# A change to a kernel

A Trainium2 kernel in raw Bass. Each change is traced through the code before it is run; then its result is given, and at the end why.

## The inputs

The reference program's inputs, by name, type and shape:

~~~text
r_dense_features: float32 [2048, 128]
ids: int32 [2048, 26]
tbl_0: float32 [1000, 128]
tbl_1: float32 [1000, 128]
tbl_2: float32 [1000, 128]
tbl_3: float32 [1000, 128]
tbl_4: float32 [1250, 128]
tbl_5: float32 [1250, 128]
tbl_6: float32 [125000, 128]
tbl_7: float32 [1000, 128]
tbl_8: float32 [1000, 128]
tbl_9: float32 [1000, 128]
tbl_10: float32 [1250, 128]
tbl_11: float32 [12500, 128]
tbl_12: float32 [1000, 128]
tbl_13: float32 [1000, 128]
tbl_14: float32 [1250, 128]
tbl_15: float32 [12500, 128]
tbl_16: float32 [1250, 128]
tbl_17: float32 [1000, 128]
tbl_18: float32 [1250, 128]
tbl_19: float32 [1000, 128]
tbl_20: float32 [1250, 128]
tbl_21: float32 [12500, 128]
tbl_22: float32 [1250, 128]
tbl_23: float32 [1000, 128]
tbl_24: float32 [1000, 128]
tbl_25: float32 [12500, 128]
W_top1: float32 [607, 512]
b_top1: float32 [512]
W_top2: float32 [512, 256]
b_top2: float32 [256]
W_top3: float32 [256, 1]
~~~

## The kernel

This version passes the check below.

~~~python
import concourse.bass as bass
from concourse import mybir
from contextlib import ExitStack
P = 128
D = 128
BATCH = 2048
TURNS = 8
SPAN = 2 * P
TABLES = 26
VECTORS = TABLES + 1
LOOKUP_TABLES = [0, 1, 2, 3, 7, 8, 9, 12, 13, 17]
LOOKUPS = len(LOOKUP_TABLES)
BLOCKS = 8
HOTS = 3
COUPLES = -(-LOOKUPS // 2)
BANK_LOADS = [len(range(n, COUPLES, 2)) for n in range(2)]
GATHER_TABLES = [t for t in range(TABLES) if t not in LOOKUP_TABLES]
GATHERS = len(GATHER_TABLES)
SLOT_VECTOR = [0] + [1 + t for t in GATHER_TABLES + LOOKUP_TABLES]
PACK = 4
PACKS = -(-GATHERS // PACK)
QUADS = 4
ROWS = P // QUADS
WIDE = 32
PAIRS, IN_BANK = 16, 8
PLACE_SAMPLE = [64 * (p // 64) + 32 * (p % 2) + p % 64 // 2 for p in range(P)]
HEIGHT = [2, 5, 8, 11, 14, 18, 20, 24, 26]
TRIPLES = len(HEIGHT)
OFFSET = [sum(HEIGHT[:t]) for t in range(TRIPLES)]
assert sum(HEIGHT) == P
COLS = 3
TERMS = COLS + 1
HIDDEN1, HIDDEN2 = 512, 256
CHUNKS1, CHUNKS2 = HIDDEN1 // P, HIDDEN2 // P
STEPS = CHUNKS1 + CHUNKS2 + 1
MID = LOOKUPS - 3
ITEMS = LOOKUPS + TERMS
RAW = 4
SPLIT_ORDER = list(range(RAW, LOOKUPS)) + list(range(RAW)) + list(range(LOOKUPS, ITEMS))
SPLIT_AT = [SPLIT_ORDER.index(n) for n in range(ITEMS)]
def build(nc, dense_t, gather_ids, lookup_ids, gather_tables, lookup_tables, w_terms, b1, w2, b2, w3, out):
    fp32, f32r, i32 = mybir.dt.float32, mybir.dt.float32r, mybir.dt.int32
    ACT = mybir.ActivationFunctionType
    ALU = mybir.AluOpType
    with ExitStack() as ctx:
        def sbuf(name, shape, dtype=fp32, stack=ctx):
            return stack.enter_context(nc.sbuf_tensor(name, shape, dtype))
        def psum(name, shape):
            return ctx.enter_context(nc.psum_tensor(name, shape, fp32))
        def sem(name):
            return ctx.enter_context(nc.semaphore(name))
        w1_high = sbuf("w1_high", [P, TERMS, HIDDEN1], f32r)
        with ExitStack() as early:
            raw_w = sbuf("raw_w", [P, TERMS + 1, HIDDEN1], stack=early)
        w1_low = sbuf("w1_low", [P, TERMS, HIDDEN1], f32r)
        h1 = sbuf("h1", [P, CHUNKS1, SPAN])
        terms_high = sbuf("terms_high", [P, 2, TERMS, P], f32r)
        terms_low = sbuf("terms_low", [P, 2, TERMS, P], f32r)
        h2 = sbuf("h2", [P, CHUNKS2, SPAN])
        gsb = sbuf("gsb", [P, VECTORS, P])
        idx = sbuf("idx", [P, 2 * TURNS, GATHERS], i32)
        ids = [sbuf(f"ids{n}", [P, 2, SPAN], i32) for n in range(2)]
        rows = [sbuf(f"rows{b}", [P, GATHERS, D]) for b in range(2)]
        vecT = sbuf("vecT", [P, SPAN, WIDE])
        terms = sbuf("terms", [P, 2, TERMS, P])
        y = sbuf("y", [1, SPAN])
        w2s = sbuf("w2s", [P, CHUNKS1, HIDDEN2])
        w3s = sbuf("w3s", [P, CHUNKS2])
        b1s = sbuf("b1s", [P, CHUNKS1])
        b2s = sbuf("b2s", [P, CHUNKS2])
        ident = sbuf("ident", [P, P])
        table_high = [sbuf(f"table_high{t}", [P, BLOCKS, D], f32r) for t in range(LOOKUPS)]
        with ExitStack() as early:
            raw_table = [sbuf(f"raw_table{t}", [P, BLOCKS, D], stack=early) for t in range(LOOKUPS)]
        table_low = [sbuf(f"table_low{t}", [P, BLOCKS, D], f32r) for t in range(LOOKUPS)]
        onehot = [sbuf(f"onehot{n}", [P, BLOCKS, SPAN], f32r) for n in range(HOTS)]
        row_number = sbuf("row_number", [P, BLOCKS])
        psI = [psum(f"psI{n}", [P, 2, SPAN]) for n in range(2)]
        psT = psum("psT", [P, 2, 512])
        psG = psum("psG", [P, 2, 512])
        psM = psum("psM", [P, 2, 512])
        idx_in = sem("idx_in")
        ids_in = [sem(f"ids_in{n}") for n in range(2)]
        dense_in = sem("dense_in")
        gathered = [[sem(f"gathered{b}_{k}") for k in range(PACKS)] for b in range(2)]
        constants_in = sem("constants_in")
        rest_zeroed = sem("rest_zeroed")
        item_in = [sem(f"item_in{n}") for n in range(ITEMS)]
        ident_zeroed = sem("ident_zeroed")
        ident_ready = sem("ident_ready")
        row_number_ready = sem("row_number_ready")
        w_dense_ready = sem("w_dense_ready")
        item_high = sem("item_high")
        raw_in_bank = sem("raw_in_bank")
        item_low = sem("item_low")
        ids_spread = [sem(f"ids_spread{n}") for n in range(2)]
        onehot_ready = sem("onehot_ready")
        looked_up = sem("looked_up")
        lookup_moved = sem("lookup_moved")
        dense_moved = sem("dense_moved")
        pack_ready = sem("pack_ready")
        scalar_packs = sem("scalar_packs")
        vector_packs = sem("vector_packs")
        gram_ready = sem("gram_ready")
        scalar_gram = sem("scalar_gram")
        vector_gram = sem("vector_gram")
        spread_in = [sem(f"spread_in{b}") for b in range(2)]
        high_ready = sem("high_ready")
        low_ready = sem("low_ready")
        mlp_ready = sem("mlp_ready")
        mlp_moved = sem("mlp_moved")
        y_stored = sem("y_stored")
        SPREAD = 16 * TRIPLES
        SP_TRIPLES = 5
        block = ctx.enter_context(nc.Block())
        def pack_slots(k):
            return min(PACK, GATHERS - k * PACK)
        V_PACKS = [[], list(range(1, PACKS, 2))]
        S_PACKS = [[k for k in range(PACKS) if k not in V_PACKS[b]] for b in range(2)]
        def pack_moved(turn, b, k):
            if k in V_PACKS[b]:
                each = [len(v) for v in V_PACKS]
                return vector_packs, turn * sum(each) + b * each[0] + V_PACKS[b].index(k) + 1
            each = [len(s) for s in S_PACKS]
            return scalar_packs, turn * sum(each) + b * each[0] + S_PACKS[b].index(k) + 1
        def pack_bank(b, k):
            return psT[:, k % 2, :] if b else psG[:, k % 2, :]
        def gram_banks(r):
            return psG if r else psT
        def item(n):
            if n < LOOKUPS:
                return raw_table[n][:, :, :], table_high[n][:, :, :], table_low[n][:, :, :]
            j = n - LOOKUPS
            return raw_w[:, j, :], w1_high[:, j, :], w1_low[:, j, :]
        def load_table(queue, n):
            queue.dma_start(raw_table[n][:, :, :].rearrange("p k d -> p (k d)"), lookup_tables[n])\
                 .then_inc(item_in[n], 16)
        def spread_triple(queue, b, t):
            flat = "p j s -> p (j s)"
            queue.dma_start(terms[OFFSET[t]:OFFSET[t] + HEIGHT[t], b, 0:COLS, :].rearrange(flat),
                            gsb[ROWS * b:ROWS * b + HEIGHT[t], COLS * t:COLS * (t + 1), :].rearrange(flat))\
                 .then_inc(spread_in[b], 16)
        @block.sync
        def _(sp):
            def load_ids(turn, q, first=False):
                if q >= 2 or not first:
                    sp.wait_ge(ids_spread[q % 2], turn * BANK_LOADS[q % 2] + q // 2)
                n = min(2, LOOKUPS - 2 * q)
                sp.dma_start(ids[q % 2][:, 0:n, :],
                             lookup_ids[turn:turn + 1, 2 * q:2 * q + n, :].to_broadcast([P, n, SPAN]))\
                  .then_inc(ids_in[q % 2], 16)
            def load_dense(turn):
                sp.dma_start(terms[:, :, COLS, :],
                             dense_t[:, turn * SPAN:(turn + 1) * SPAN].rearrange("d (b s) -> d b s", b=2))\
                  .then_inc(dense_in, 16)
            def spread(turn, b, triples=TRIPLES):
                sp.wait_ge(scalar_gram, turn * 4 + 2 * b + 2)
                sp.wait_ge(vector_gram, turn * 4 + 2 * b + 2)
                for t in range(triples):
                    spread_triple(sp, b, t)
            load_ids(0, 0, True)
            sp.dma_start(idx[:, :, :], gather_ids).then_inc(idx_in, 16)
            load_table(sp, 0)
            load_ids(0, 1, True)
            for n in range(2, 6):
                load_table(sp, n)
            load_ids(0, 2)
            load_table(sp, 6)
            load_table(sp, 7)
            load_ids(0, 3)
            load_table(sp, 8)
            load_table(sp, 9)
            load_dense(0)
            for j in range(TERMS):
                sp.dma_start(raw_w[:, j, :], w_terms[:, j, :]).then_inc(item_in[LOOKUPS + j], 16)
            sp.dma_start(raw_w[:, TERMS, :], w_terms[:, TERMS, :]).then_inc(item_in[ITEMS - 1], 16)
            load_ids(0, 4)
            sp.dma_start(w2s[:, :, :], w2.rearrange("(k p) n -> p k n", p=P)).then_inc(constants_in, 16)
            sp.dma_start(w3s[:, :], w3).then_inc(constants_in, 16)
            sp.dma_start(b1s[:, :], b1).then_inc(constants_in, 16)
            sp.dma_start(b2s[:, :], b2).then_inc(constants_in, 16)
            load_ids(1, 1)
            load_ids(1, 0)
            def ids_and_spreads(turn, more):
                if more:
                    load_ids(turn + 1, 0)
                    load_ids(turn + 1, 3)
                    load_ids(turn + 1, 2)
                spread(turn, 0)
                if more:
                    load_ids(turn + 1, 4)
                spread(turn, 1, TRIPLES if more else SP_TRIPLES)
            def one_turn(turn, more):
                if more:
                    load_ids(turn + 1, 1)
                sp.wait_ge(low_ready, turn * 2)
                load_dense(turn)
                ids_and_spreads(turn, more)
            load_ids(1, 3)
            load_ids(1, 2)
            spread(0, 0)
            load_ids(1, 4)
            spread(0, 1)
            for turn in range(1, TURNS):
                one_turn(turn, turn < TURNS - 1)
        @block.gpsimd
        def _(pool):
            pool.memset(ident[:, :], 0.0).then_inc(ident_zeroed, 1)
            pool.iota(row_number[:, :], pattern=[[1, BLOCKS]], base=0, channel_multiplier=BLOCKS,
                      allow_small_or_imprecise_dtypes=True)\
                .then_inc(row_number_ready, 1)
            pool.wait_ge(ident_zeroed, 1)
            pool.affine_select(out=ident[:, :], in_=ident[:, :], compare_op=ALU.not_equal, fill=1.0,
                               base=0, pattern=[[-1, P]], channel_multiplier=1).then_inc(ident_ready, 1)
            def split_weights():
                for n in range(LOOKUPS, ITEMS):
                    raw, high, low = item(n)
                    pool.wait_ge(item_high, SPLIT_AT[n] + 1)
                    pool.wait_ge(item_low, SPLIT_AT[n])
                    pool.tensor_tensor(low, raw, high.bitcast(fp32), ALU.subtract).then_inc(item_low, 1)
            pool.wait_ge(idx_in, 16)
            for turn in range(TURNS):
                if turn == 1:
                    pool.wait_ge(item_in[ITEMS - 1], 2 * 16)
                    pool.tensor_tensor(raw_w[:, COLS, :], raw_w[:, COLS, :], raw_w[:, TERMS, :], ALU.add)\
                        .then_inc(w_dense_ready, 1)
                for b in range(2):
                    for s, table in enumerate(gather_tables):
                        k = s // PACK
                        if (turn, b, s) == (1, 0, 3 * PACK):
                            split_weights()
                        if turn and s % PACK == 0:
                            pool.wait_ge(pack_ready, (turn - 1) * (2 * PACKS) + b * PACKS + k + 1)
                        pool.indirect_dma_start(
                            out=rows[b][:, s, :], out_offset=None, in_=table,
                            in_offset=bass.IndirectOffsetOnAxis(ap=idx[:, 2 * turn + b, s:s + 1], axis=0),
                        ).then_inc(gathered[b][k], 16)
        @block.tensor
        def _(pe):
            def look_up(turn, u, first=False):
                if u >= 2:
                    pe.wait_ge(lookup_moved, turn * LOOKUPS + u - 1)
                elif not first:
                    pe.wait_ge(scalar_gram, turn * 4 - 1)
                    pe.wait_ge(vector_gram, turn * 4 - 1)
                if first and u < RAW:
                    pe.wait_ge(item_in[u], 16)
                elif first:
                    pe.wait_ge(item_low, SPLIT_AT[u] + 1)
                pe.wait_ge(onehot_ready, turn * LOOKUPS + u + 1)
                o = psT[:, u % 2, 0:SPAN]
                for k in range(BLOCKS):
                    hot = onehot[u % HOTS][:, k, :]
                    if first and u < RAW:
                        last = pe.matmul(o, raw_table[u][:, k, :], hot.bitcast(fp32),
                                         start=k == 0, stop=k == BLOCKS - 1)
                        continue
                    pe.matmul(o, table_high[u][:, k, :], hot, start=k == 0, stop=False)
                    last = pe.matmul(o, table_low[u][:, k, :], hot, start=False, stop=k == BLOCKS - 1)
                last.then_inc(looked_up, 1)
            def transpose(turn, b, k, first=False):
                pe.wait_ge(gathered[b][k], (turn + 1) * (16 * pack_slots(k)))
                if k >= 2:
                    pe.wait_ge(*pack_moved(turn, b, k - 2))
                elif b == 1:
                    pe.wait_ge(scalar_gram, turn * 4 + 1)
                    pe.wait_ge(vector_gram, turn * 4 + 1)
                elif not first:
                    pe.wait_ge(scalar_gram, turn * 4)
                    pe.wait_ge(vector_gram, turn * 4)
                for s in range(pack_slots(k)):
                    last = pe.transpose(pack_bank(b, k)[:, s * P:(s + 1) * P], rows[b][:, k * PACK + s, :], ident[:, :])
                last.then_inc(pack_ready, 1)
            def gram_ready_to_go(turn, b):
                for k in range(max(0, PACKS - 3), PACKS):
                    pe.wait_ge(*pack_moved(turn, b, k))
                if b == 0:
                    pe.wait_ge(lookup_moved, turn * LOOKUPS + LOOKUPS)
                    pe.wait_ge(dense_moved, turn + 1)
                else:
                    pe.wait_ge(scalar_gram, turn * 4 + 2)
                    pe.wait_ge(vector_gram, turn * 4 + 2)
            def gram(b):
                for r in range(2):
                    for i in range(PAIRS):
                        h, g = divmod(i, IN_BANK)
                        for t in range(2):
                            at = b * P + 64 * t + 2 * (PAIRS * r + i)
                            last = pe.matmul(gram_banks(r)[64 * t:64 * t + 64, h, g * 2 * VECTORS:(g + 1) * 2 * VECTORS],
                                             vecT[:, at:at + 2, :].rearrange("d s v -> d (s v)"),
                                             vecT[:, at:at + 2, 0:VECTORS], start=True, stop=True)
                    last.then_inc(gram_ready, 1)
            def layer1(m, c):
                if c == 0:
                    pe.wait_ge(high_ready, m * 2 + 2)
                    pe.wait_ge(mlp_moved, m * STEPS)
                    pe.wait_ge(item_low, ITEMS)
                    pe.wait_ge(constants_in, 16 * 4)
                elif c >= 2:
                    pe.wait_ge(mlp_moved, m * STEPS + c - 1)
                w = slice(c * P, (c + 1) * P)
                o = psM[:, c % 2, 0:SPAN]
                for j in range(TERMS):
                    pe.matmul(o, w1_high[:, j, w], terms_high[:, :, j, :], start=j == 0, stop=False)
                    pe.matmul(o, w1_low[:, j, w], terms_high[:, :, j, :], start=False, stop=False)
                if c == 0:
                    pe.wait_ge(low_ready, m * 2 + 2)
                for j in range(TERMS):
                    last = pe.matmul(o, w1_high[:, j, w], terms_low[:, :, j, :], start=False, stop=j == TERMS - 1)
                last.then_inc(mlp_ready, 1)
            def layer2(m, c, chunks):
                pe.wait_ge(mlp_moved, m * STEPS + max(chunks[-1] + 1, CHUNKS1 - 1 + c))
                for k in chunks:
                    last = pe.matmul(psM[:, c % 2, 0:SPAN], w2s[:, k, c * P:(c + 1) * P], h1[:, k, :],
                                     start=k == 0, stop=k == CHUNKS1 - 1)
                if chunks[-1] == CHUNKS1 - 1:
                    last.then_inc(mlp_ready, 1)
            def layer3(m):
                for k in range(CHUNKS2):
                    pe.wait_ge(mlp_moved, m * STEPS + CHUNKS1 + k + 1)
                    last = pe.matmul(psM[0:1, 0, 0:SPAN], w3s[:, k:k + 1], h2[:, k, :],
                                     start=k == 0, stop=k == CHUNKS2 - 1)
                last.then_inc(mlp_ready, 1)
            pe.wait_ge(ident_ready, 1)
            def lookups_and_packs(turn, first=False):
                for u in range(MID):
                    look_up(turn, u, first)
                transpose(turn, 0, 0, first)
                transpose(turn, 0, 1, first)
                look_up(turn, MID, first)
                for k in range(2, PACKS):
                    transpose(turn, 0, k)
                for u in range(MID + 1, LOOKUPS):
                    look_up(turn, u, first)
            pe.wait_ge(rest_zeroed, 1)
            lookups_and_packs(0, True)
            gram_ready_to_go(0, 0)
            gram(0)
            for k in range(PACKS):
                transpose(0, 1, k)
            gram_ready_to_go(0, 1)
            gram(1)
            pe.wait_ge(item_low, LOOKUPS)
            FIRST, SECOND = range(CHUNKS1 // 2), range(CHUNKS1 // 2, CHUNKS1)
            with pe.Fori(1, TURNS) as turn:
                lookups_and_packs(turn)
                layer1(turn - 1, 0)
                gram_ready_to_go(turn, 0)
                gram(0)
                for c in range(1, CHUNKS1):
                    layer1(turn - 1, c)
                transpose(turn, 1, 0)
                transpose(turn, 1, 1)
                layer2(turn - 1, 0, FIRST)
                for k in range(2, PACKS):
                    transpose(turn, 1, k)
                layer2(turn - 1, 0, SECOND)
                layer2(turn - 1, 1, range(CHUNKS1))
                gram_ready_to_go(turn, 1)
                gram(1)
                layer3(turn - 1)
            last_turn = TURNS - 1
            for c in range(CHUNKS1):
                layer1(last_turn, c)
            pe.wait_ge(mlp_moved, last_turn * STEPS + CHUNKS1)
            for c in range(CHUNKS2):
                layer2(last_turn, c, range(CHUNKS1))
            layer3(last_turn)
        def move_gram(move, b, r, q):
            at = ROWS * q + PAIRS * r
            y = q % 2 * VECTORS
            return move(gsb[ROWS * b:ROWS * b + VECTORS, :, at:at + PAIRS].rearrange("f v (h g) -> f v h g", h=2),
                        gram_banks(r)[ROWS * q:ROWS * q + VECTORS, :, 0:IN_BANK * 2 * VECTORS]
                        .rearrange("f h (g w) -> f w h g", w=2 * VECTORS)[:, y:y + VECTORS, :, :])
        def pack_places(b, k):
            n = pack_slots(k)
            return (vecT[:, b * P:(b + 1) * P, 1 + k * PACK:1 + k * PACK + n],
                    pack_bank(b, k)[:, 0:n * P].rearrange("d (s p) -> d p s", s=n))
        @block.vector
        def _(dve):
            def make_onehot(turn, u, first=False):
                n = u // 2 % 2
                dve.wait_ge(ids_spread[n], turn * BANK_LOADS[n] + u // 4 + 1)
                if u >= HOTS:
                    dve.wait_ge(looked_up, turn * LOOKUPS + u - HOTS + 1)
                elif not first:
                    dve.wait_ge(looked_up, turn * LOOKUPS - ((LOOKUPS - 1 - u) % HOTS))
                dve.tensor_tensor(onehot[u % HOTS][:, :, :],
                                  psI[n][:, u % 2, :].unsqueeze(1).to_broadcast([P, BLOCKS, SPAN]),
                                  row_number[:, :].unsqueeze(2).to_broadcast([P, BLOCKS, SPAN]),
                                  ALU.is_equal).then_inc(onehot_ready, 1)
            def pack(turn, b, k):
                dve.wait_ge(pack_ready, turn * (2 * PACKS) + b * PACKS + k + 1)
                dve.tensor_copy(*pack_places(b, k)).then_inc(vector_packs, 1)
            def gram(turn, b, first=False):
                if not first:
                    dve.wait_ge(spread_in[b], turn * SPREAD)
                for r in range(2):
                    dve.wait_ge(gram_ready, turn * 4 + 2 * b + r + 1)
                    for q in (2, 3):
                        last = move_gram(dve.tensor_copy, b, r, q)
                    last.then_inc(vector_gram, 1)
            def low_table(n):
                _, high, low = item(n)
                dve.wait_ge(item_high, SPLIT_AT[n] + 1)
                dve.wait_ge(raw_in_bank, SPLIT_AT[n] + 1)
                dve.tensor_tensor(low.rearrange("p k d -> p (k d)"), psM[:, :, :].rearrange("p m n -> p (m n)"),
                                  high.bitcast(fp32).rearrange("p k d -> p (k d)"), ALU.subtract).then_inc(item_low, 1)
            def low_terms(m, b):
                dve.wait_ge(high_ready, m * 2 + b + 1)
                dve.tensor_tensor(terms_low[:, b, :, :], terms[:, b, :, :], terms_high[:, b, :, :].bitcast(fp32),
                                  ALU.subtract).then_inc(low_ready, 1)
            dve.memset(vecT[:, :, VECTORS:WIDE], 0.0).then_inc(rest_zeroed, 1)
            dve.wait_ge(row_number_ready, 1)
            for u in range(HOTS):
                make_onehot(0, u, True)
            for u in range(HOTS, LOOKUPS):
                if RAW + u - HOTS < LOOKUPS:
                    low_table(RAW + u - HOTS)
                make_onehot(0, u)
            low_table(0)
            low_table(1)
            make_onehot(1, 0)
            gram(0, 0, True)
            pack(0, 1, V_PACKS[1][0])
            low_table(2)
            for k in V_PACKS[1][1:]:
                pack(0, 1, k)
            make_onehot(1, 1)
            gram(0, 1, True)
            low_table(3)
            make_onehot(1, 2)
            def one_turn(turn, more):
                for u in range(HOTS, LOOKUPS - 1):
                    make_onehot(turn, u)
                low_terms(turn - 1, 0)
                low_terms(turn - 1, 1)
                make_onehot(turn, LOOKUPS - 1)
                if more:
                    for u in range(HOTS):
                        make_onehot(turn + 1, u)
                gram(turn, 0)
                for k in V_PACKS[1]:
                    pack(turn, 1, k)
                gram(turn, 1)
            with dve.Fori(1, TURNS - 1) as turn:
                one_turn(turn, True)
            one_turn(TURNS - 1, False)
            low_terms(TURNS - 1, 0)
            low_terms(TURNS - 1, 1)
        @block.scalar
        def _(act):
            def spread_ids(turn, q, first=False):
                if q >= 2:
                    act.wait_ge(onehot_ready, turn * LOOKUPS + 2 * (q - 1))
                elif not first:
                    act.wait_ge(onehot_ready, turn * LOOKUPS - 2 * ((COUPLES - 1 - q) % 2))
                n = min(2, LOOKUPS - 2 * q)
                act.wait_ge(ids_in[q % 2], turn * (16 * BANK_LOADS[q % 2]) + 16 * (q // 2 + 1))
                n = min(2, LOOKUPS - 2 * q)
                act.activation(psI[q % 2][:, 0:n, :], ids[q % 2][:, 0:n, :], ACT.Copy).then_inc(ids_spread[q % 2], 1)
            def high_item(n):
                raw, high, _ = item(n)
                if n == ITEMS - 1:
                    act.wait_ge(w_dense_ready, 1)
                else:
                    act.wait_ge(item_in[n], 16)
                act.activation(high, raw, ACT.Copy).then_inc(item_high, 1)
            def raw_to_bank(n):
                if SPLIT_AT[n]:
                    act.wait_ge(item_low, SPLIT_AT[n])
                else:
                    act.wait_ge(item_in[n], 16)
                act.activation(psM[:, :, :].rearrange("p m n -> p (m n)"), item(n)[0].rearrange("p k d -> p (k d)"),
                               ACT.Copy).then_inc(raw_in_bank, 1)
            def move_lookup(turn, u, first=False):
                act.wait_ge(looked_up, turn * LOOKUPS + u + 1)
                if u == 0 and not first:
                    act.wait_ge(gram_ready, turn * 4)
                act.activation(vecT[:, :, 1 + GATHERS + u], psT[:, u % 2, 0:SPAN], ACT.Copy)\
                   .then_inc(lookup_moved, 1)
            def move_dense(turn):
                act.wait_ge(dense_in, turn * 16 + 16)
                for y in range(2):
                    last = act.activation(
                        vecT[:, :, 0].rearrange("d (b t i y) -> d b t i y", b=2, t=2, y=2)[:, :, :, :, y],
                        terms[:, :, COLS, :].rearrange("d b (t y i) -> d b t y i", t=2, y=2)[:, :, :, y, :], ACT.Copy)
                last.then_inc(dense_moved, 1)
            def pack(turn, b, k):
                act.wait_ge(pack_ready, turn * (2 * PACKS) + b * PACKS + k + 1)
                act.activation(*pack_places(b, k), ACT.Copy).then_inc(scalar_packs, 1)
            def gram(turn, b, first=False):
                if not first:
                    act.wait_ge(spread_in[b], turn * SPREAD)
                for r in range(2):
                    act.wait_ge(gram_ready, turn * 4 + 2 * b + r + 1)
                    for q in (0, 1):
                        last = move_gram(lambda to, of: act.activation(to, of, ACT.Copy), b, r, q)
                    last.then_inc(scalar_gram, 1)
            def high_terms(m, b):
                act.wait_ge(spread_in[b], m * SPREAD + SPREAD)
                act.activation(terms_high[:, b, :, :], terms[:, b, :, :], ACT.Copy).then_inc(high_ready, 1)
            def relu1(m, c):
                act.wait_ge(mlp_ready, m * STEPS + c + 1)
                act.activation(h1[:, c, :], psM[:, c % 2, 0:SPAN], ACT.Relu, bias=b1s[:, c:c + 1])\
                   .then_inc(mlp_moved, 1)
            def relu2(m, c):
                act.wait_ge(mlp_ready, m * STEPS + CHUNKS1 + c + 1)
                act.activation(h2[:, c, :], psM[:, c % 2, 0:SPAN], ACT.Relu, bias=b2s[:, c:c + 1])\
                   .then_inc(mlp_moved, 1)
            def store_y(m):
                act.wait_ge(mlp_ready, m * STEPS + STEPS)
                act.wait_ge(y_stored, m * 16 + 16)
                act.activation(y[:, :], psM[0:1, 0, 0:SPAN], ACT.Copy).then_inc(mlp_moved, 1)
                act.wait_ge(mlp_moved, m * STEPS + STEPS)
                act.dma_start(out[:, bass.ds(m * SPAN, SPAN)], y[:, :]).then_inc(y_stored, 16)
            act.sem_inc(y_stored, 16)
            load_table(act, 1)
            spread_ids(0, 0, True)
            spread_ids(0, 1, True)
            high_item(RAW)
            raw_to_bank(RAW)
            for u in range(MID):
                move_lookup(0, u, True)
                if u % 2 == 0 and u // 2 + 2 < COUPLES:
                    spread_ids(0, u // 2 + 2)
                n = SPLIT_ORDER[1 + u]
                high_item(n)
                if n >= RAW:
                    raw_to_bank(n)
            pack(0, 0, 0)
            pack(0, 0, 1)
            move_lookup(0, MID, True)
            spread_ids(1, 1)
            raw_to_bank(0)
            for k in range(2, PACKS):
                pack(0, 0, k)
            high_item(RAW - 2)
            high_item(RAW - 1)
            for u in range(MID + 1, LOOKUPS):
                move_lookup(0, u, True)
                if u == MID + 1:
                    spread_ids(1, 0)
                    move_dense(0)
            raw_to_bank(1)
            raw_to_bank(2)
            act.wait_ge(constants_in, 16 * 4)
            gram(0, 0, True)
            for k in S_PACKS[1]:
                pack(0, 1, k)
            raw_to_bank(3)
            spread_ids(1, 2)
            gram(0, 1, True)
            for n in range(LOOKUPS, ITEMS):
                high_item(n)
            def one_turn(turn, more):
                for u in range(MID):
                    move_lookup(turn, u)
                    if u % 2 == 0 and 3 <= u // 2 + 2 < COUPLES:
                        spread_ids(turn, u // 2 + 2)
                high_terms(turn - 1, 0)
                high_terms(turn - 1, 1)
                pack(turn, 0, 0)
                pack(turn, 0, 1)
                move_lookup(turn, MID)
                if more:
                    spread_ids(turn + 1, 1)
                for k in range(2, PACKS):
                    pack(turn, 0, k)
                for u in range(MID + 1, LOOKUPS):
                    move_lookup(turn, u)
                    if u == MID + 1:
                        move_dense(turn)
                        if more:
                            spread_ids(turn + 1, 0)
                relu1(turn - 1, 0)
                gram(turn, 0)
                for c in range(1, CHUNKS1):
                    relu1(turn - 1, c)
                for k in S_PACKS[1]:
                    pack(turn, 1, k)
                if more:
                    spread_ids(turn + 1, 2)
                relu2(turn - 1, 0)
                relu2(turn - 1, 1)
                gram(turn, 1)
                store_y(turn - 1)
                if not more:
                    act.wait_ge(vector_gram, turn * 4 + 4)
                    for t in range(SP_TRIPLES, TRIPLES):
                        spread_triple(act, 1, t)
            with act.Fori(1, TURNS - 1) as turn:
                one_turn(turn, True)
            one_turn(TURNS - 1, False)
            last_turn = TURNS - 1
            high_terms(last_turn, 0)
            high_terms(last_turn, 1)
            for c in range(CHUNKS1):
                relu1(last_turn, c)
            for c in range(CHUNKS2):
                relu2(last_turn, c)
            store_y(last_turn)
            act.wait_ge(y_stored, 16 * (TURNS + 1))
def kernel(**inputs):
    import numpy as np
    import concourse.bacc as bacc
    from concourse.bass_utils import run_bass_kernel_spmd
    nc = bacc.Bacc("TRN2", target_bir_lowering=False, num_devices=1, dynamic_dma_scratch_size=8192)
    arrays = {}
    def give(name, a):
        a = np.ascontiguousarray(a)
        arrays[name] = a
        return nc.dram_tensor(name, a.shape, mybir.dt.from_np(a.dtype), kind="ExternalInput").ap()
    w1 = np.asarray(inputs["W_top1"])
    row_of_pair = {}
    for f in range(VECTORS):
        for g in range(f + 1, VECTORS):
            row_of_pair[f, g] = D + len(row_of_pair)
    w_terms = np.zeros((P, TERMS + 1, HIDDEN1), w1.dtype)
    for g in range(VECTORS):
        t, j = divmod(g, COLS)
        for f in range(g):
            u, v = sorted((SLOT_VECTOR[f], SLOT_VECTOR[g]))
            w_terms[OFFSET[t] + f, j] = w1[row_of_pair[u, v]]
    w_terms[:, COLS] = w1[:D]
    w_terms[:, COLS + 1] = w1[D + len(row_of_pair):]
    ids = np.asarray(inputs["ids"]).reshape(2 * TURNS, P, TABLES)[:, PLACE_SAMPLE, :].reshape(BATCH, TABLES)
    def on_partitions(t):
        table = np.asarray(inputs[f"tbl_{t}"])
        padded = np.zeros((P * BLOCKS, D), table.dtype)
        padded[:len(table)] = table
        return padded.reshape(P, BLOCKS * D)
    out = nc.dram_tensor("y_out", (1, BATCH), mybir.dt.float32, kind="ExternalOutput").ap()
    build(nc,
          give("dense_t", np.asarray(inputs["r_dense_features"]).T),
          give("gather_ids", ids[:, GATHER_TABLES].reshape(2 * TURNS, P, GATHERS).transpose(1, 0, 2)),
          give("lookup_ids", ids[:, LOOKUP_TABLES].reshape(TURNS, SPAN, LOOKUPS).transpose(0, 2, 1)),
          [give(f"tbl_{t}", inputs[f"tbl_{t}"]) for t in GATHER_TABLES],
          [give(f"tbl_{t}", on_partitions(t)) for t in LOOKUP_TABLES],
          give("w_terms", w_terms),
          give("b1", np.asarray(inputs["b_top1"]).reshape(CHUNKS1, P).T),
          give("w2", inputs["W_top2"]),
          give("b2", np.asarray(inputs["b_top2"]).reshape(CHUNKS2, P).T),
          give("w3", np.asarray(inputs["W_top3"]).reshape(CHUNKS2, P).T),
          out)
    r = run_bass_kernel_spmd(nc, [arrays], core_ids=[0])
    return r.results[0]["y_out"].reshape(BATCH, 1)
~~~

## The check

Each version is built for the chip and then run in the instruction-level simulator with its race detector on. The run must end, and the outputs must be finite and agree with the reference within bounds. A version can fail by a data race, a semaphore race, a deadlock, NaN or inf, wrong values, a read of memory that it has not written, or a refusal by the build. The simulator fills memory that was never written with NaN and refuses most reads of bytes that still belong to an earlier tile.

## Change 1, to the kernel above

~~~diff
--- before.py
+++ after.py
@@ -33,6 +33,7 @@
 HIDDEN1, HIDDEN2 = 512, 256
 CHUNKS1, CHUNKS2 = HIDDEN1 // P, HIDDEN2 // P
 STEPS = CHUNKS1 + CHUNKS2 + 1
+WARM = 28
 MID = LOOKUPS - 3
 ITEMS = LOOKUPS + TERMS
 RAW = 4
@@ -79,7 +80,9 @@
         psT = psum("psT", [P, 2, 512])
         psG = psum("psG", [P, 2, 512])
         psM = psum("psM", [P, 2, 512])
-        idx_in = sem("idx_in")
+        idx_in = [sem(f"idx_in{n}") for n in range(2)]
+        first_ids_in = sem("first_ids_in")
+        first_ids_spread = sem("first_ids_spread")
         ids_in = [sem(f"ids_in{n}") for n in range(2)]
         dense_in = sem("dense_in")
         gathered = [[sem(f"gathered{b}_{k}") for k in range(PACKS)] for b in range(2)]
@@ -105,13 +108,15 @@
         scalar_gram = sem("scalar_gram")
         vector_gram = sem("vector_gram")
         spread_in = [sem(f"spread_in{b}") for b in range(2)]
+        pool_spread_in = sem("pool_spread_in")
         high_ready = sem("high_ready")
         low_ready = sem("low_ready")
         mlp_ready = sem("mlp_ready")
         mlp_moved = sem("mlp_moved")
         y_stored = sem("y_stored")
         SPREAD = 16 * TRIPLES
-        SP_TRIPLES = 5
+        ACT_TRIPLES, POOL_TRIPLES = [5, 6], [0, 1, 2, 3]
+        SP_TRIPLES = [t for t in range(TRIPLES) if t not in ACT_TRIPLES + POOL_TRIPLES]
         block = ctx.enter_context(nc.Block())
         def pack_slots(k):
             return min(PACK, GATHERS - k * PACK)
@@ -132,14 +137,16 @@
                 return raw_table[n][:, :, :], table_high[n][:, :, :], table_low[n][:, :, :]
             j = n - LOOKUPS
             return raw_w[:, j, :], w1_high[:, j, :], w1_low[:, j, :]
+        def last_bank(c):
+            return psM[:, c, 0:SPAN] if c < 2 else psI[c - 2][:, 0, :]
         def load_table(queue, n):
             queue.dma_start(raw_table[n][:, :, :].rearrange("p k d -> p (k d)"), lookup_tables[n])\
                  .then_inc(item_in[n], 16)
-        def spread_triple(queue, b, t):
+        def spread_triple(queue, b, t, done=None):
             flat = "p j s -> p (j s)"
             queue.dma_start(terms[OFFSET[t]:OFFSET[t] + HEIGHT[t], b, 0:COLS, :].rearrange(flat),
                             gsb[ROWS * b:ROWS * b + HEIGHT[t], COLS * t:COLS * (t + 1), :].rearrange(flat))\
-                 .then_inc(spread_in[b], 16)
+                 .then_inc(spread_in[b] if done is None else done, 16)
         @block.sync
         def _(sp):
             def load_ids(turn, q, first=False):
@@ -153,16 +160,17 @@
                 sp.dma_start(terms[:, :, COLS, :],
                              dense_t[:, turn * SPAN:(turn + 1) * SPAN].rearrange("d (b s) -> d b s", b=2))\
                   .then_inc(dense_in, 16)
-            def spread(turn, b, triples=TRIPLES):
+            def spread(turn, b, triples=range(TRIPLES)):
                 sp.wait_ge(scalar_gram, turn * 4 + 2 * b + 2)
                 sp.wait_ge(vector_gram, turn * 4 + 2 * b + 2)
-                for t in range(triples):
+                for t in triples:
                     spread_triple(sp, b, t)
-            load_ids(0, 0, True)
-            sp.dma_start(idx[:, :, :], gather_ids).then_inc(idx_in, 16)
+            sp.dma_start(idx[:, 0:2, :], gather_ids[:, 0:2, :]).then_inc(idx_in[0], 16)
             load_table(sp, 0)
+            sp.dma_start(ids[0][:, 1, :], lookup_ids[0:1, 1, :].to_broadcast([P, SPAN])).then_inc(ids_in[0], 16)
+            load_table(sp, 1)
             load_ids(0, 1, True)
-            for n in range(2, 6):
+            for n in (4, 2, 5, 3):
                 load_table(sp, n)
             load_ids(0, 2)
             load_table(sp, 6)
@@ -170,11 +178,12 @@
             load_ids(0, 3)
             load_table(sp, 8)
             load_table(sp, 9)
+            load_ids(0, 4)
             load_dense(0)
+            sp.dma_start(idx[:, 2:, :], gather_ids[:, 2:, :]).then_inc(idx_in[1], 16)
             for j in range(TERMS):
                 sp.dma_start(raw_w[:, j, :], w_terms[:, j, :]).then_inc(item_in[LOOKUPS + j], 16)
             sp.dma_start(raw_w[:, TERMS, :], w_terms[:, TERMS, :]).then_inc(item_in[ITEMS - 1], 16)
-            load_ids(0, 4)
             sp.dma_start(w2s[:, :, :], w2.rearrange("(k p) n -> p k n", p=P)).then_inc(constants_in, 16)
             sp.dma_start(w3s[:, :], w3).then_inc(constants_in, 16)
             sp.dma_start(b1s[:, :], b1).then_inc(constants_in, 16)
@@ -189,7 +198,7 @@
                 spread(turn, 0)
                 if more:
                     load_ids(turn + 1, 4)
-                spread(turn, 1, TRIPLES if more else SP_TRIPLES)
+                spread(turn, 1, range(TRIPLES) if more else SP_TRIPLES)
             def one_turn(turn, more):
                 if more:
                     load_ids(turn + 1, 1)
@@ -218,9 +227,10 @@
                     pool.wait_ge(item_high, SPLIT_AT[n] + 1)
                     pool.wait_ge(item_low, SPLIT_AT[n])
                     pool.tensor_tensor(low, raw, high.bitcast(fp32), ALU.subtract).then_inc(item_low, 1)
-            pool.wait_ge(idx_in, 16)
+            pool.wait_ge(idx_in[0], 16)
             for turn in range(TURNS):
                 if turn == 1:
+                    pool.wait_ge(idx_in[1], 16)
                     pool.wait_ge(item_in[ITEMS - 1], 2 * 16)
                     pool.tensor_tensor(raw_w[:, COLS, :], raw_w[:, COLS, :], raw_w[:, TERMS, :], ALU.add)\
                         .then_inc(w_dense_ready, 1)
@@ -235,6 +245,10 @@
                             out=rows[b][:, s, :], out_offset=None, in_=table,
                             in_offset=bass.IndirectOffsetOnAxis(ap=idx[:, 2 * turn + b, s:s + 1], axis=0),
                         ).then_inc(gathered[b][k], 16)
+            pool.wait_ge(scalar_gram, 4 * TURNS)
+            pool.wait_ge(vector_gram, 4 * TURNS)
+            for t in POOL_TRIPLES:
+                spread_triple(pool, 1, t, pool_spread_in)
         @block.tensor
         def _(pe):
             def look_up(turn, u, first=False):
@@ -360,11 +374,36 @@
                 gram(1)
                 layer3(turn - 1)
             last_turn = TURNS - 1
+            pe.wait_ge(high_ready, TURNS * 2)
+            pe.wait_ge(low_ready, TURNS * 2)
+            for c in (3, 2, 1, 0):
+                if c == 0:
+                    pe.wait_ge(mlp_moved, last_turn * STEPS)
+                w = slice(c * P, (c + 1) * P)
+                pe.matmul(last_bank(c), w1_high[:, COLS, w], terms_high[:, :, COLS, :], start=True, stop=False)
+                pe.matmul(last_bank(c), w1_low[:, COLS, w], terms_high[:, :, COLS, :], start=False, stop=False)
+                pe.matmul(last_bank(c), w1_high[:, COLS, w], terms_low[:, :, COLS, :], start=False, stop=False)
+            pe.wait_ge(scalar_gram, TURNS * 4)
+            pe.wait_ge(vector_gram, TURNS * 4)
+            for n in range(WARM):
+                pe.matmul(psT[:, n % 2, 0:SPAN], table_high[0][:, n % BLOCKS, :], onehot[0][:, n % BLOCKS, :],
+                          start=True, stop=True)
+            pe.wait_ge(high_ready, TURNS * 2 + 1)
             for c in range(CHUNKS1):
-                layer1(last_turn, c)
+                w = slice(c * P, (c + 1) * P)
+                for j in range(COLS):
+                    pe.matmul(last_bank(c), w1_high[:, j, w], terms_high[:, :, j, :], start=False, stop=False)
+                    pe.matmul(last_bank(c), w1_low[:, j, w], terms_high[:, :, j, :], start=False, stop=False)
+                if c == 0:
+                    pe.wait_ge(low_ready, TURNS * 2 + 1)
+                for j in range(COLS):
+                    last = pe.matmul(last_bank(c), w1_high[:, j, w], terms_low[:, :, j, :],
+                                     start=False, stop=j == COLS - 1)
+                last.then_inc(mlp_ready, 1)
+            layer2(last_turn, 0, range(CHUNKS1 - 1))
             pe.wait_ge(mlp_moved, last_turn * STEPS + CHUNKS1)
-            for c in range(CHUNKS2):
-                layer2(last_turn, c, range(CHUNKS1))
+            layer2(last_turn, 0, [CHUNKS1 - 1])
+            layer2(last_turn, 1, range(CHUNKS1))
             layer3(last_turn)
         def move_gram(move, b, r, q):
             at = ROWS * q + PAIRS * r
@@ -380,13 +419,17 @@
         def _(dve):
             def make_onehot(turn, u, first=False):
                 n = u // 2 % 2
-                dve.wait_ge(ids_spread[n], turn * BANK_LOADS[n] + u // 4 + 1)
+                if first and u == 0:
+                    dve.wait_ge(first_ids_spread, 1)
+                else:
+                    dve.wait_ge(ids_spread[n], turn * BANK_LOADS[n] + u // 4 + 1)
                 if u >= HOTS:
                     dve.wait_ge(looked_up, turn * LOOKUPS + u - HOTS + 1)
                 elif not first:
                     dve.wait_ge(looked_up, turn * LOOKUPS - ((LOOKUPS - 1 - u) % HOTS))
                 dve.tensor_tensor(onehot[u % HOTS][:, :, :],
-                                  psI[n][:, u % 2, :].unsqueeze(1).to_broadcast([P, BLOCKS, SPAN]),
+                                  (psM[:, 0, 0:SPAN] if first and u == 0 else psI[n][:, u % 2, :])
+                                  .unsqueeze(1).to_broadcast([P, BLOCKS, SPAN]),
                                   row_number[:, :].unsqueeze(2).to_broadcast([P, BLOCKS, SPAN]),
                                   ALU.is_equal).then_inc(onehot_ready, 1)
             def pack(turn, b, k):
@@ -406,6 +449,9 @@
                 dve.wait_ge(raw_in_bank, SPLIT_AT[n] + 1)
                 dve.tensor_tensor(low.rearrange("p k d -> p (k d)"), psM[:, :, :].rearrange("p m n -> p (m n)"),
                                   high.bitcast(fp32).rearrange("p k d -> p (k d)"), ALU.subtract).then_inc(item_low, 1)
+            def low_last(first, end):
+                dve.tensor_tensor(terms_low[:, 1, first:end, :], terms[:, 1, first:end, :],
+                                  terms_high[:, 1, first:end, :].bitcast(fp32), ALU.subtract).then_inc(low_ready, 1)
             def low_terms(m, b):
                 dve.wait_ge(high_ready, m * 2 + b + 1)
                 dve.tensor_tensor(terms_low[:, b, :, :], terms[:, b, :, :], terms_high[:, b, :, :].bitcast(fp32),
@@ -419,16 +465,15 @@
                     low_table(RAW + u - HOTS)
                 make_onehot(0, u)
             low_table(0)
+            make_onehot(1, 0)
             low_table(1)
-            make_onehot(1, 0)
+            low_table(2)
             gram(0, 0, True)
-            pack(0, 1, V_PACKS[1][0])
-            low_table(2)
-            for k in V_PACKS[1][1:]:
+            low_table(3)
+            for k in V_PACKS[1]:
                 pack(0, 1, k)
             make_onehot(1, 1)
             gram(0, 1, True)
-            low_table(3)
             make_onehot(1, 2)
             def one_turn(turn, more):
                 for u in range(HOTS, LOOKUPS - 1):
@@ -442,12 +487,16 @@
                 gram(turn, 0)
                 for k in V_PACKS[1]:
                     pack(turn, 1, k)
+                if not more:
+                    low_terms(turn, 0)
+                    dve.wait_ge(high_ready, TURNS * 2)
+                    low_last(COLS, TERMS)
                 gram(turn, 1)
             with dve.Fori(1, TURNS - 1) as turn:
                 one_turn(turn, True)
             one_turn(TURNS - 1, False)
-            low_terms(TURNS - 1, 0)
-            low_terms(TURNS - 1, 1)
+            dve.wait_ge(high_ready, TURNS * 2 + 1)
+            low_last(0, COLS)
         @block.scalar
         def _(act):
             def spread_ids(turn, q, first=False):
@@ -471,6 +520,7 @@
                     act.wait_ge(item_low, SPLIT_AT[n])
                 else:
                     act.wait_ge(item_in[n], 16)
+                    act.wait_ge(onehot_ready, 1)
                 act.activation(psM[:, :, :].rearrange("p m n -> p (m n)"), item(n)[0].rearrange("p k d -> p (k d)"),
                                ACT.Copy).then_inc(raw_in_bank, 1)
             def move_lookup(turn, u, first=False):
@@ -500,23 +550,33 @@
             def high_terms(m, b):
                 act.wait_ge(spread_in[b], m * SPREAD + SPREAD)
                 act.activation(terms_high[:, b, :, :], terms[:, b, :, :], ACT.Copy).then_inc(high_ready, 1)
-            def relu1(m, c):
+            def high_last_dense():
+                act.activation(terms_high[:, 1, COLS, :], terms[:, 1, COLS, :], ACT.Copy).then_inc(high_ready, 1)
+            def high_last_pairs():
+                act.wait_ge(spread_in[1], TURNS * SPREAD - 16 * len(POOL_TRIPLES))
+                act.wait_ge(pool_spread_in, 16 * len(POOL_TRIPLES))
+                act.activation(terms_high[:, 1, 0:COLS, :], terms[:, 1, 0:COLS, :], ACT.Copy).then_inc(high_ready, 1)
+            def relu1(m, c, bank=None):
                 act.wait_ge(mlp_ready, m * STEPS + c + 1)
-                act.activation(h1[:, c, :], psM[:, c % 2, 0:SPAN], ACT.Relu, bias=b1s[:, c:c + 1])\
+                act.activation(h1[:, c, :], psM[:, c % 2, 0:SPAN] if bank is None else bank, ACT.Relu, bias=b1s[:, c:c + 1])\
                    .then_inc(mlp_moved, 1)
             def relu2(m, c):
                 act.wait_ge(mlp_ready, m * STEPS + CHUNKS1 + c + 1)
                 act.activation(h2[:, c, :], psM[:, c % 2, 0:SPAN], ACT.Relu, bias=b2s[:, c:c + 1])\
                    .then_inc(mlp_moved, 1)
-            def store_y(m):
+            def move_y(m):
                 act.wait_ge(mlp_ready, m * STEPS + STEPS)
                 act.wait_ge(y_stored, m * 16 + 16)
                 act.activation(y[:, :], psM[0:1, 0, 0:SPAN], ACT.Copy).then_inc(mlp_moved, 1)
+            def store_y(m):
                 act.wait_ge(mlp_moved, m * STEPS + STEPS)
                 act.dma_start(out[:, bass.ds(m * SPAN, SPAN)], y[:, :]).then_inc(y_stored, 16)
             act.sem_inc(y_stored, 16)
-            load_table(act, 1)
-            spread_ids(0, 0, True)
+            act.dma_start(ids[0][:, 0, :], lookup_ids[0:1, 0, :].to_broadcast([P, SPAN])).then_inc(first_ids_in, 16)
+            act.wait_ge(first_ids_in, 16)
+            act.activation(psM[:, 0, 0:SPAN], ids[0][:, 0, :], ACT.Copy).then_inc(first_ids_spread, 1)
+            act.wait_ge(ids_in[0], 16)
+            act.activation(psI[0][:, 1, :], ids[0][:, 1, :], ACT.Copy).then_inc(ids_spread[0], 1)
             spread_ids(0, 1, True)
             high_item(RAW)
             raw_to_bank(RAW)
@@ -528,11 +588,11 @@
                 high_item(n)
                 if n >= RAW:
                     raw_to_bank(n)
+            raw_to_bank(0)
             pack(0, 0, 0)
             pack(0, 0, 1)
             move_lookup(0, MID, True)
             spread_ids(1, 1)
-            raw_to_bank(0)
             for k in range(2, PACKS):
                 pack(0, 0, k)
             high_item(RAW - 2)
@@ -546,9 +606,9 @@
             raw_to_bank(2)
             act.wait_ge(constants_in, 16 * 4)
             gram(0, 0, True)
+            raw_to_bank(3)
             for k in S_PACKS[1]:
                 pack(0, 1, k)
-            raw_to_bank(3)
             spread_ids(1, 2)
             gram(0, 1, True)
             for n in range(LOOKUPS, ITEMS):
@@ -583,22 +643,27 @@
                     spread_ids(turn + 1, 2)
                 relu2(turn - 1, 0)
                 relu2(turn - 1, 1)
+                if not more:
+                    high_terms(turn, 0)
+                    high_last_dense()
                 gram(turn, 1)
+                move_y(turn - 1)
+                if not more:
+                    act.wait_ge(scalar_gram, turn * 4 + 4)
+                    act.wait_ge(vector_gram, turn * 4 + 4)
+                    for t in ACT_TRIPLES:
+                        spread_triple(act, 1, t)
                 store_y(turn - 1)
-                if not more:
-                    act.wait_ge(vector_gram, turn * 4 + 4)
-                    for t in range(SP_TRIPLES, TRIPLES):
-                        spread_triple(act, 1, t)
             with act.Fori(1, TURNS - 1) as turn:
                 one_turn(turn, True)
             one_turn(TURNS - 1, False)
             last_turn = TURNS - 1
-            high_terms(last_turn, 0)
-            high_terms(last_turn, 1)
+            high_last_pairs()
             for c in range(CHUNKS1):
-                relu1(last_turn, c)
+                relu1(last_turn, c, last_bank(c))
             for c in range(CHUNKS2):
                 relu2(last_turn, c)
+            move_y(last_turn)
             store_y(last_turn)
             act.wait_ge(y_stored, 16 * (TURNS + 1))
 def kernel(**inputs):
~~~

### Trace

1. The diff, in order.
   - `WARM = 28`.
   - `idx_in` becomes two semaphores. New: `first_ids_in`, `first_ids_spread`, `pool_spread_in`.
   - `SP_TRIPLES` becomes the list [4,7,8]. ACT takes [5,6] and Pool takes [0,1,2,3].
   - `last_bank`: psM banks 0 and 1, then psI[0] and psI[1].
   - SP: idx is split, ids[0] column 1 is loaded alone, tables are reordered, and `load_ids(0, 4)` moves earlier.
   - Pool: waits on `idx_in[1]` and issues four spread DMAs at the end.
   - PE: new tail with dense terms first, warm matmuls in psT, and pairs later.
   - DVE: the first one-hot reads psM, the `low_table` order changes, and `low_last` is new.
   - ACT: first ids go to psM, `raw_to_bank` moves, `high_last_*` is new, and `store_y` is split into `move_y` and `store_y`.

2. First ids. ACT loads ids[0][:,0,:] (`first_ids_in` 16) and copies it to psM[:,0,0:256] (`first_ids_spread` 1). It then waits `ids_in[0]` 16 and writes psI[0][:,1,:] (`ids_spread[0]` 1). The one-hot for u=0 waits `first_ids_spread`; u=1 waits `ids_spread[0]` 1. Could `load_ids(0, 2)` overwrite column 0 too early? It waits `ids_spread[0]` >= 1, raised by the later of two ACT instructions. The Trainium skill's TensorE and PSUM pages call that queue strict FIFO, and the first copy precedes it. The counts stay at one 16 per load: `spread_ids(0, 2)` needs 32 and gets 16+16.

3. Could `raw_to_bank(4)` overwrite psM bank 0 before DVE reads it? SPLIT_AT[4]=0, so it takes the else branch, which now has `act.wait_ge(onehot_ready, 1)`. Later calls wait on `item_low`, which follows on DVE. DVE reading psM bank 0 beside ACT writing psI[0] uses different banks.

4. SP order. Tables 0,1,4,2,5,3,6,7,8,9 are each loaded once. `load_ids(0, 4)` waits `ids_spread[0]` >= 2, from `spread_ids(0, 2)` at ACT's u=0. Before that ACT needs table 4, `looked_up` 1 (table 0) and ids load 2, all issued earlier on SP. No cycle. idx columns 0:2 serve turn 0, and `idx_in[1]` is awaited before turn 1 uses columns 2 and 3.

5. `raw_to_bank(0)` before `pack(0, 0, 0)` waits `item_low` 6, from `low_table(9)` in DVE's u=8 trip. Up to there DVE needs at most `looked_up` 5, `ids_spread[1]` 2 and `raw_in_bank` 6. ACT's u=0..6 loop supplies the banks (tables 5..9 after 4), and PE reaches look_up 6 with `item_low` 3. It ends without a cycle.

6. DVE next: `low_table(0)`, then `make_onehot(1, 0)` waiting `ids_spread[0]` 4 and `looked_up` 10. ACT does `spread_ids(1, 0)` after `move_lookup(0, 8)`, needing `onehot_ready` 10 and `ids_in[0]` 64; SP's `load_ids(1, 0)` needs `ids_spread[0]` 3. All are available. `raw_to_bank(1)` needs 7, `raw_to_bank(2)` needs 8 and `low_table(2)` gives 9. Both engines do gram(0,0), then ACT's `raw_to_bank(3)` needs 9 and `low_table(3)` gets `raw_in_bank` 10. PE transposes k=2 and k=3 need packs 0 and 1, done by ACT and DVE in order. table_low aliases raw_table: tables 0..3 are overwritten only after DVE's own waits on `looked_up` 7, past look_up 3, and after `item_high`.

7. Last turn, high and low counts. high_ready: 14 from turns 0..6, 15 by `high_terms(7, 0)`, 16 by dense, 17 by pairs. low_ready matches: 14, 15, 16, 17. `high_terms(7, 0)` waits `spread_in[0]` 1152; SP's `spread(7, 0)` needs grams 30, which both engines finish earlier. Do these writes hit operands layer1(6) still reads? ACT has passed `relu2(6, 1)`, whose `mlp_ready` comes after every layer1(6). DVE inherits that through `high_ready` 15 and 16. `move_dense(7)` already awaited dense_in 128.

8. PE's dense pass waits high 16 and low 16, then writes psI[1], psI[0], psM 1, psM 0. psI: PE waited `onehot_ready` 80, so DVE has read every id and ACT spreads no more. psM 1: `layer3(6)` waited for relu2 c=1. psM 0: `mlp_moved` 49 is reached by `move_y(6)`, which needs `mlp_ready` 49 and `y_stored` 112 = 16+6*16. Each psI tensor is 2*256*4 = 2048 bytes, one bank, so four open groups have four banks. By the Trainium skill's PSUM page a first matmul clears its whole bank, and none is shared. Later matmuls with start=False accumulate j=0..2, giving all three products per term.

9. Warm matmuls write psT after scalar_gram and vector_gram 32, so its last readers are done. `onehot[0]` and `table_high[0]` were written long before and have no later writer. The results are not read.

10. Spreads. `spread_in[1]`: 7*144=1008, plus SP 48 and ACT 32, gives 1088; `high_last_pairs` waits 1152-64=1088. Pool adds 64 to `pool_spread_in`, awaited at 64. Might Pool overwrite terms[:,1,0:3] while turn 6's copies are read? It waits both grams 32; `high_terms(6, 1)` and `low_terms(6, 1)` precede those on their engines, and gsb is complete on both sides. The dense column COLS is disjoint. Pool's DMAs are SBUF to SBUF with no transpose, legal there.

11. Tail of the MLP. mlp_ready goes 50..53 from c=0..3. `layer2(7, 0, range(3))` waits 49+3=52, so psM 0 is read and h1[0..2] are ready. relu1(3) reads psI[1], a different bank. After 53 the last chunk closes the group, then c=1 writes psM 1, read already. h1 was free since relu2(6). `move_y(7)` waits `y_stored` 128 = 16+7*16; the final wait of 144 matches eight stores.

12. Riskiest access: the dense pass into psI and psM while other work is live. It closes by `onehot_ready` 80 and `pe.wait_ge(mlp_moved, last_turn * STEPS)`. The semaphores grow by four, to roughly 60 of the 256 on the core, of which some are reserved, and no SBUF tensor grows. No fault remains from the trace; the forecast is a pass.

Verdict before the run: it passes the check (chance of passing: 88 in 100).

### Result

The version passed the check. It also gave the right result on a Trainium2 chip.

## Why change 1 passed

A near version failed with a data race:

~~~text
PsumBankConflict: PSUM bank conflict (core 0): Activation WRITE(psI0) and the earlier DVE READ(psI0) both use PSUM bank 0, partitions 0-31, and nothing orders them: the earlier instruction is DVE instruction #2 and engine Activation is only synchronized with DVE instructions through #0.
Prior Instruction I-2162 : DVE TensorTensor wait:S[first_ids_spread]>=1 out=[dt.float32r@onehot0_set:[[2048, 128], [1, 2048]]] in=[dt.float32@psI0_set:[[512, 128], [0, 8], [1, 256]], dt.float32@row_number_set:[[8, 128], [1, 8], [0, 256]]] op=AluOpType.is_equal  update:S[onehot_ready]++1
[cut]
~~~

From that version to this one (the hunks that bear on the fault; 3 others are left out):

~~~diff
--- before.py
+++ after.py
@@ -434,5 +429,6 @@
                     dve.wait_ge(looked_up, turn * LOOKUPS - ((LOOKUPS - 1 - u) % HOTS))
                 dve.tensor_tensor(onehot[u % HOTS][:, :, :],
-                                  psI[n][:, u % 2, :].unsqueeze(1).to_broadcast([P, BLOCKS, SPAN]),
+                                  (psM[:, 0, 0:SPAN] if first and u == 0 else psI[n][:, u % 2, :])
+                                  .unsqueeze(1).to_broadcast([P, BLOCKS, SPAN]),
                                   row_number[:, :].unsqueeze(2).to_broadcast([P, BLOCKS, SPAN]),
                                   ALU.is_equal).then_inc(onehot_ready, 1)
@@ -525,4 +521,5 @@
                 else:
                     act.wait_ge(item_in[n], 16)
+                    act.wait_ge(onehot_ready, 1)
                 act.activation(psM[:, :, :].rearrange("p m n -> p (m n)"), item(n)[0].rearrange("p k d -> p (k d)"),
                                ACT.Copy).then_inc(raw_in_bank, 1)
@@ -578,5 +575,5 @@
             act.dma_start(ids[0][:, 0, :], lookup_ids[0:1, 0, :].to_broadcast([P, SPAN])).then_inc(first_ids_in, 16)
             act.wait_ge(first_ids_in, 16)
-            act.activation(psI[0][:, 0, :], ids[0][:, 0, :], ACT.Copy).then_inc(first_ids_spread, 1)
+            act.activation(psM[:, 0, 0:SPAN], ids[0][:, 0, :], ACT.Copy).then_inc(first_ids_spread, 1)
             act.wait_ge(ids_in[0], 16)
             act.activation(psI[0][:, 1, :], ids[0][:, 1, :], ACT.Copy).then_inc(ids_spread[0], 1)
~~~

The place most easily broken is the split first id load. Ids for u=0 and u=1 used to reach `psI[0]` in one ACT copy that DVE awaited through `ids_spread`. Now they arrive in two ACT copies, and DVE starts its first one-hot after `first_ids_spread` alone, while ACT goes on to write `psI[0][:, 1, :]` with only `act.wait_ge(ids_in[0], 16)` before it.

In the near version the first copy also went to `psI[0][:, 0, :]`. Both columns lie in one 2048-byte bank, so the ACT write and DVE's read of column 0 met in it unordered. The message names this: Activation WRITE(psI0) against DVE READ(psI0), the DVE instruction waiting `S[first_ids_spread]>=1`. The written column is not printed; column 1 is likely. The Trainium skill's PSUM page says different addresses in one bank and quadrant still collide on the chip.

Here the first copy and the DVE read use `psM[:, 0, 0:SPAN]`, so the write to psI[0] meets no reader. The next ACT write to psM bank 0 is `raw_to_bank(RAW)`, held by the new `act.wait_ge(onehot_ready, 1)`. Other psI reuse stays behind `onehot_ready`. In the tail, PE writes psI after the last one-hot and psM bank 0 after `mlp_moved` 49.

The trace in hindsight. The forecast was right. Steps 2 and 3 decide it: distinct banks, then the `onehot_ready` wait before `raw_to_bank(4)`.

Step 5 holds on a recount: look_up 6 waits SPLIT_AT[6]+1 = 3, and `make_onehot(0, 7)`, the last one-hot before `low_table(9)`, waits `looked_up` 7-3+1 = 5. The strict FIFO order of ScalarE's queue, which step 2 uses, is stated on the Trainium skill's PSUM and TensorE pages. The argument there stands.

Step 12's "riskiest access" is the tail; the near failure lay in the first ids, which steps 2 and 3 had closed. The chip result settles the doubt over Pool's final spreads only for the run made.

To carry over. When one PSUM fill is split so that a consumer may start after its first part, check that the second part's write is in another bank or quadrant from that read or waits for it; disjoint columns do not suffice. Check the next writer of any bank borrowed instead.
